# A change to a kernel

A Trainium2 kernel in raw Bass. Each change is traced through the code before it is run; then its result is given, and at the end why.

## The inputs

From the reference program:

~~~python
kernel_name = 'mk_seq_preln_d1_jaxref_r8_d914cf'
_drawn_inputs = setup_inputs
def setup_inputs(seed: int=0):
    np.random.seed(seed)
    _w = jnp.asarray
    def _L0_attn_setup():
        import jax, jax.numpy as jnp
        import numpy as np
        N_HEADS = 16
        HEAD_DIM = 64
        DIM = 128
        BATCH = 2
        SEQ = 256
        key = jax.random.key(seed)
        ks = jax.random.split(key, 6)
        hd = N_HEADS * HEAD_DIM
        scale_in = 1.0 / np.sqrt(DIM)
        scale_out = 1.0 / np.sqrt(hd)
        return {'x': jax.random.normal(ks[0], (BATCH, SEQ, DIM), dtype=jnp.float32), 'Wq': jax.random.normal(ks[1], (DIM, hd), dtype=jnp.float32) * scale_in, 'Wk': jax.random.normal(ks[2], (DIM, hd), dtype=jnp.float32) * scale_in, 'Wv': jax.random.normal(ks[3], (DIM, hd), dtype=jnp.float32) * scale_in, 'Wo': jax.random.normal(ks[4], (hd, DIM), dtype=jnp.float32) * scale_out, 'bo': jnp.zeros((DIM,), dtype=jnp.float32)}
    _L0_attn_in = _L0_attn_setup()
    def _L0_ffn_setup():
        import jax, jax.numpy as jnp
        import numpy as np
        NUM_EXPERTS = 160
        TOP_K = 8
        ROUTED_SCALE = 2.5
        HIDDEN = 128
        INTER = 64
        key = jax.random.key(seed)
        ks = jax.random.split(key, 7)
        B, S = (1, 256)
        return {'hidden_states': jax.random.normal(ks[0], (B, S, HIDDEN), dtype=jnp.float32), 'router_w': jax.random.normal(ks[1], (NUM_EXPERTS, HIDDEN), dtype=jnp.float32) * 0.02, 'expert_bias': jnp.zeros((NUM_EXPERTS,), dtype=jnp.float32), 'w_gate': jax.random.normal(ks[2], (NUM_EXPERTS, INTER, HIDDEN), dtype=jnp.float32) * 0.02, 'w_down': jax.random.normal(ks[3], (NUM_EXPERTS, HIDDEN, INTER), dtype=jnp.float32) * 0.02, 'w_gate_shared': jax.random.normal(ks[4], (INTER, HIDDEN), dtype=jnp.float32) * 0.02, 'w_down_shared': jax.random.normal(ks[5], (HIDDEN, INTER), dtype=jnp.float32) * 0.02}
    _L0_ffn_in = _L0_ffn_setup()
    _d = {'L0_attn_x': _L0_attn_in['x'], 'L0_attn_Wq': _L0_attn_in['Wq'], 'L0_attn_Wk': _L0_attn_in['Wk'], 'L0_attn_Wv': _L0_attn_in['Wv'], 'L0_attn_Wo': _L0_attn_in['Wo'], 'L0_attn_bo': _L0_attn_in['bo'], 'L0_ffn_router_w': _L0_ffn_in['router_w'], 'L0_ffn_expert_bias': _L0_ffn_in['expert_bias'], 'L0_ffn_w_gate': _L0_ffn_in['w_gate'], 'L0_ffn_w_down': _L0_ffn_in['w_down'], 'L0_ffn_w_gate_shared': _L0_ffn_in['w_gate_shared'], 'L0_ffn_w_down_shared': _L0_ffn_in['w_down_shared']}
    _x0 = _d['L0_attn_x']
    _d['L0_attn_x'] = jax.random.normal(jax.random.fold_in(jax.random.key(seed), 1), (16, 256, 128), dtype=_x0.dtype)
    del _x0
    return _d
def setup_inputs(seed=0):
    import zlib
    import numpy as np
    out = dict(_drawn_inputs(seed))
    spreads = {'L0_attn_bo': (0.0, 0.1), 'L0_ffn_expert_bias': (0.0, 0.578)}
    factors = {'L0_ffn_router_w': 3.685,
     'L0_ffn_w_gate': 3.522,
     'L0_ffn_w_down': 3.508,
     'L0_ffn_w_gate_shared': 3.117,
     'L0_ffn_w_down_shared': 3.07}
    for name, (base, spread) in spreads.items():
        noise = np.random.default_rng([zlib.crc32(name.encode()), seed]).standard_normal(out[name].shape)
        drawn = base * np.exp(spread * noise) if base else spread * noise
        out[name] = jnp.asarray(drawn.astype(out[name].dtype))
    for name, factor in factors.items():
        out[name] = (out[name] * factor).astype(out[name].dtype)
    return out
~~~

## The kernel

This version passes the check below. Parts that the changes do not touch are left out, as marked.

~~~python
import concourse.bass as bass
from concourse import mybir
from contextlib import ExitStack
F32 = mybir.dt.float32
F32R = mybir.dt.float32r
BF16 = mybir.dt.bfloat16
I32 = mybir.dt.int32
U32 = mybir.dt.uint32
ALU = mybir.AluOpType
ACT = mybir.ActivationFunctionType
AX = mybir.AxisListType
P = 128
B, SEQ, D = 16, 256, 128
H, DH = 16, 64
G = H // 2
T = B * SEQ
NT = T // P
TB = SEQ // P
E, INTER, TOPK = 160, 64, 8
ROUTED_SCALE = 2.5
EPS = 1e-5
NSTEP = B * G
HB = 64
NBLK = T * TOPK // HB + 2 * E
GB = 8
RW = GB * HB // P
RING = 4
YR = 4
W_EARLY, W_LATE = 5, 4
ACT_EARLY, ACT_LATE = 7, 28
E_LATE = 20
SEQ_BLK = SEQ * TOPK // HB
SEALED = B - 2
FRESH = E + SEALED * SEQ_BLK
COMBINE_FROM = 10
STORE_LAG = 5
NGRP = NBLK // GB
CLEAR = NBLK * HB // 1024
CLEAR_A = 22
BC = -(-NBLK // P)
TURNS = NGRP // RING
assert NGRP % RING == 0 and (TURNS - COMBINE_FROM) % YR == 0 and NT % YR == 0
assert (E + 2 * SEQ_BLK) * HB <= CLEAR_A * 1024 and CLEAR % 2 == 0 and CLEAR_A % 2 == 0
TILES_BY = [3 * j // 2 for j in range(TURNS - COMBINE_FROM + 1)]
assert RING * COMBINE_FROM >= (E + SEQ_BLK) // GB + RING and TURNS - COMBINE_FROM == B and TILES_BY[-1] % YR == 0
LEAD, LATE_RANKS, LATE_TABLE = 4, 3, 33
TILES = [0, 2, 1, 3, 4, 6, 5, 7]
SCAT = [1, 2, 1, 2, 2, 3, 3, 2]
SCAT_G = 1
WIN = 3
MARK = 2.0 ** 22
HALF_UP = 0.5 - 0.5 / HB
WIN_LATE = FRESH // P
TABLE_A = 3
assert sum(SCAT) == TB * TOPK and FRESH % (RING * GB) == 0
assert NBLK == FRESH + E + 2 * SEQ_BLK and WIN_LATE + WIN >= BC and TABLE_A <= WIN_LATE
def build(nc, x, wq, wk, wv, wo, bo, rwT, ebias, wgd, wgsT, wdsT, out):
    slot_x = nc.dram_tensor("slot_x", [NBLK * HB, D], F32).ap()
    block_y = nc.dram_tensor("block_y", [NBLK * HB, D], F32).ap()
    ffn_xT = nc.dram_tensor("ffn_xT", [B * D, SEQ], F32).ap()
    with ExitStack() as ctx:
        def sb(name, shape, dt=F32, at=ctx):
            return at.enter_context(nc.sbuf_tensor(name, shape, dt))
        def sem(name):
            return ctx.enter_context(nc.semaphore(name))
        def wait(eng, s, value):
            if not isinstance(value, int) or value > 0:
                eng.wait_ge(s, value)
        def copied_by_dve(n):
            if not isinstance(n, int):
                return W_LATE
            if n == 0:
                return 0
            return W_EARLY if n < ACT_EARLY else GB if n < ACT_LATE else W_LATE
        def act_copies(n):
            if not isinstance(n, int):
                return n - (ACT_LATE - ACT_EARLY)
            return min(n, ACT_EARLY) if n < ACT_LATE else n - (ACT_LATE - ACT_EARLY)
        held = {}
        def wait_apart(eng, s, value):
            if isinstance(value, int):
                wait(eng, s, value)
            else:
                eng.reg_mov(held[eng], value)
                eng.wait_ge(consts, 5)
                eng.wait_ge(s, held[eng])
# ... lines 87 to 99 left out
        with actx:
            def sa(name, shape, dt=F32):
                return sb(name, shape, dt, actx)
# ... lines 103 to 110 left out
            newest = sa("newest", [P, E])
            xn2T = sa("xn2T", [D, SEQ])
            z_sb = sa("z_sb", [P, TB, E])
            repl = sa("repl", [P, TB, E])
# ... lines 115 to 151 left out
            v_sb = sa("v_sb", [P, 2, TB, 2, P])
            p_sb = sa("p_sb", [P, 2, 2, TB, SEQ])
            pT_sb = sa("pT_sb", [P, 2, 2, TB, SEQ])
            oT_sb = sa("oT_sb", [P, 2, SEQ])
            negmax = sa("negmax", [P, 2, 2, TB])
            rowsum = sa("rowsum", [P, 2, 2, TB])
# ... lines 158 to 161 left out
            rs1 = sa("rs1", [P, TB])
            qk_sb = sa("qk_sb", [P, 2, 2, SEQ])
            xn1 = sa("xn1", [P, TB, D])
            xnT_hi = sa("xnT_hi", [D, SEQ], F32R)
            xnT_lo = sa("xnT_lo", [D, SEQ], F32R)
            wq_hi = sa("wq_hi", [D, H * DH], F32R)
            wq_lo = sa("wq_lo", [D, H * DH], F32R)
# ... lines 169 to 176 left out
        yg = sb("yg", [P, YR, TOPK, D])
        acc = sb("acc", [P, YR, D])
        xbT = sb("xbT", [D, 2, RW, P])
        h_b = sb("h_b", [P, 2, GB // 2, HB])
        y_b = sb("y_b", [P, 2, RW, D])
        w_b = sb("w_b", [P, RING, GB, INTER + D])
        xb = sb("xb", [P, RING, RW, D])
        blk_i = sb("blk_i", [P, NBLK], I32)
        tok_idx = sb("tok_idx", [P, 2, YR, TOPK], U32)
        w_all = sb("w_all", [P, E, INTER + D])
        xs = xn2_src[:].rearrange("p i d -> p (i d)")
        hs = x_res[0:INTER, NT:NT + TB, :].rearrange("p i d -> p (i d)")
        def bank(name, n=1, c=ctx):
            return c.enter_context(nc.psum_tensor(name, [P, n, 512], F32))
        psS = bank("psS", 2)
        psT = bank("psT", 2)
        psY = bank("psY")
        psVM = bank("psVM")
        psO = bank("psO")
        psA = bank("psA")
        consts = sem("consts")
        s = {}
        for name in """x0_in x_in wq_in wk_in wv_in c_in we_in zfill_a zfill_b yfill w_hi_ok w_lo_ok
                ln1_st ln1_ag ln1_ve ln1_rs ln1_xn xt_ps xt_hi xt_lo
                yq_ps qk_ok v_ps v_ok s_ps nm_ok p_ok ri_ok pn_ok pna_ok pnd_ok t_ps pt0_ok pt1_ok o_ps ot_ok ao_ps
                xb_ok x1_ok ln2_st ln2_ag ln2_ve ln2_rs ln2_xn x2t_ps x2t_ok x2_st xs_in seal_ok lg_ps z_ok ez_ok den_ok
                pr_ok top_ok rep_ok mask_ok rk_ps d_ok s8_ok su_ok xs_ok eo_ok ti_ok eq_ok eqw_ok
                wc_ok wi_ok wn_ok we_ok wr_ok scat scat_l
                b_ps b_dve b_pool tab_ok new_ok scan_ok fn_ok sh_ok mv_ok dq_ok pl_ok nw_ok st_ok bw_ok ow_ok le_ok fr_ok fx_ok
                be_ok pa_ok pb_ok pab_ok pcd_ok pc_ok pd_ok po_ok
                w_cp wa_cp xt2_ps xt2_ok g_ps h_ok y_ps y_ok
                idx_cp sh_ps hs_ok sho_ps shared_ok yw_ok y4_ok y2_ok ys_ok acc_ok""".split():
            s[name] = sem(name)
        ld = [sem(f"load{i}") for i in range(RING)]
        sty = [sem(f"store_y{i}") for i in range(2)]
        gat = [sem(f"gather{i}") for i in range(YR)]
        sto = [sem(f"store_out{i}") for i in range(YR)]
        def experts_of(eng, n, first=0, count=GB):
            _, chosen = nc.values_load_multi_w_load_instructions(
                blk_i[0:1, bass.ds(n * GB + first, count)], [eng.engine], min_val=0, max_val=E - 1,
                skip_runtime_bounds_check_because="the table holds min(expert, E - 1) of experts from 0")
            return chosen
        def live(b, g, lag, last=NSTEP):
            return not isinstance(b, int) or 0 <= G * b + g - lag < last
        def seq(b, lag):
            return not isinstance(b, int) or 0 <= b - lag < B
        def is_last(b, lag):
            return isinstance(b, int) and b - lag == B - 1
        def sequences(eng, body):
            body(0)
            body(1)
            body(2)
            body(3)
            with eng.Fori(4, B) as b:
                body(b)
            body(B)
            body(B + 1)
            body(B + 2)
        def heads(m, k):
            return m[:, k // 2 * 8 + k % 2:k // 2 * 8 + 8:2, :]
        def probs_transposed(eng, copy, h, g, u):
            wait(eng, s["t_ps"], 2 * u + h + 1)
            wait(eng, s["o_ps"], u - 1)
            copy(pT_sb[:, (g - 3) % 2, h].rearrange("p a t -> p (a t)"), psT[:, h, :]).then_inc(s[f"pt{h}_ok"], 1)
        block = ctx.enter_context(nc.Block())
        @block.sync
        def _(sp):
# ... lines 244 to 257 left out
            def cleared(rows, c, n):
                v = rows.rearrange("(c p k) d -> p c (k d)", p=P, k=8)
                return v[:, bass.ds(c, n), :], zero[:, :].unsqueeze(1).broadcast_to([P, n, 8 * D])
# ... lines 261 to 274 left out
            sp.wait_ge(s["v_ps"], G // 2 * B)
            sp.wait_ge(s["xt_lo"], B + 1)
            for i in range(E_LATE // 10):
                sp.dma_start(w_all[:, 10 * i:10 * i + 10], wgd[:, 10 * i:10 * i + 10]).then_inc(s["we_in"], 16)
# ... lines 279 to 281 left out
            def load_group(it, r, first):
                n = RING * it + r
                if not first:
                    sp.wait_ge(s["xt2_ps"], n - RING + 1)
                sp.dma_start(xb[:, r].rearrange("p k d -> p (k d)"),
                             xv[bass.ds(n, 1)].rearrange("o p f -> (o p) f")).then_inc(ld[r], 16)
            def store_y(n, par):
                sp.wait_ge(s["y_ok"], n + 1)
                sp.dma_start(yv[bass.ds(n, 1)].rearrange("o p f -> (o p) f"),
                             y_b[:, par].rearrange("p k d -> p (k d)")).then_inc(sty[par], 16)
            def turn(it, chunk=None):
                for r in range(RING):
                    load_group(it, r, False)
                    store_y(RING * it + (r - STORE_LAG), (r - STORE_LAG) % 2)
                if chunk is not None:
                    wait(sp, s["sh_ps"], chunk)
                    sp.dma_start(xs, xT[chunk]).then_inc(s["xs_in"], 16)
            xT = ffn_xT.rearrange("(b p) t -> b p t", p=D)
            ov = out.rearrange("b s d -> (b s) d").rearrange("(n p) d -> n p d", p=P)
            def store_out(n, r):
                sp.wait_ge(s["acc_ok"], n + 1)
                sp.dma_start(ov[bass.ds(n, 1)].rearrange("o p d -> (o p) d"), acc[:, r, :]).then_inc(sto[r], 16)
# ... lines 304 to 331 left out
        def _(pe):
            def split_product(dst, wsl, xsl, last):
                for n, (a, c) in enumerate(((0, 0), (0, 1), (1, 0))):
                    m = pe.matmul(dst, wsl[a], xsl[c], start=(n == 0), stop=(n == 2))
                if last is not None:
                    m.then_inc(last, 1)
            def scores(par):
                for qt in range(TB):
                    for h in range(2):
                        r = slice(h * DH, (h + 1) * DH)
                        m = pe.matmul(psS[:, h, qt * SEQ:(qt + 1) * SEQ], qk_sb[r, par, 0, qt * P:(qt + 1) * P],
                                      qk_sb[r, par, 1, :], start=True, stop=True)
                        if qt == TB - 1:
                            m.then_inc(s["s_ps"], 1)
            def body(b, steps=G):
                for g in range(steps):
                    step = G * b + g
                    if live(b, g, 0):
                        if g == 0:
                            wait(pe, s["xt_hi"], b + 1)
                            wait(pe, s["xt_lo"], b + 1)
                        wait(pe, s["qk_ok"], step)
                        cols = slice(g * P, (g + 1) * P)
                        for i, (hi, lo) in enumerate(((wq_hi, wq_lo), (wk_hi, wk_lo))):
                            split_product(psY[:, 0, i * SEQ:(i + 1) * SEQ], (hi[:, cols], lo[:, cols]),
                                          (xnT_hi[:], xnT_lo[:]), s["yq_ps"] if i == 1 else None)
                    if live(b, g, 3):
                        u = step - 3
                        for h in range(2):
# ... lines 361 to 363 left out
                            for qt in range(TB):
                                for kt in range(TB):
                                    m = pe.transpose(psT[:, h, kt * SEQ + qt * P:kt * SEQ + (qt + 1) * P],
                                                     p_sb[:, (g - 3) % 2, h, qt, kt * P:(kt + 1) * P], ident[:])
                            m.then_inc(s["t_ps"], 1)
                    if live(b, g, 4):
                        u = step - 4
                        wait(pe, s["ot_ok"], u + 1)
# ... lines 372 to 385 left out
                    if g == 1 and isinstance(b, int) and b == B:
                        pe.wait_ge(s["be_ok"], SEALED)
                        pe.wait_ge(s["qk_ok"], NSTEP)
                        table(psY[:, 0, :], 0, TABLE_A)
                    if g == 4 and seq(b, 1):
                        values_read(b, 2)
                        ffn_transposes(b)
                    if g == 6 and seq(b, 1):
                        values_read(b, 3)
                        logits(b)
                    if g == 6 and live(b, g, 0):
                        wait(pe, s["ot_ok"], step - 3)
                        input_transpose(b + 1)
                    if live(b, g, 1):
                        u = step - 1
                        wait(pe, s["qk_ok"], u + 1)
                        wait(pe, s["p_ok"], 4 * u)
                        scores((g - 1) % 2)
                    if live(b, g, 3):
                        u = step - 3
                        wait(pe, s["pt0_ok"], u + 1)
                        wait(pe, s["pt1_ok"], u + 1)
                        wait(pe, s["ot_ok"], u)
                        if g == 7 and live(b, g, 0):
                            wait(pe, s["xt_lo"], b + 2)
                        for kt in range(TB):
                            for h in range(2):
                                m = pe.matmul(psO[h * DH:(h + 1) * DH, 0, 0:SEQ],
                                              v_sb[:, (g - 3) // 2 % 2, kt, (g - 3) % 2, h * DH:(h + 1) * DH],
                                              pT_sb[:, (g - 3) % 2, h, kt, :], start=(kt == 0), stop=(kt == TB - 1))
                        m.then_inc(s["o_ps"], 1)
                    if g % 2 == 0 and live(b, g, 0):
                        values(b, g)
            def values(b, g):
                wait(pe, s["v_ok"], G // 2 * b + g // 2)
                if g == 0 and seq(b, 2):
                    wait(pe, s["d_ok"], b - 1)
                if g == 4 and seq(b, 1):
                    wait(pe, s["x2t_ok"], b)
                if g == 6 and seq(b, 1):
                    wait(pe, s["z_ok"], b)
                for i in range(TB):
                    r = slice(i * P, (i + 1) * P)
                    c = slice(g * P, (g + 2) * P)
                    split_product(psVM[:, 0, i * 2 * P:(i + 1) * 2 * P], (xnT_hi[:, r], xnT_lo[:, r]),
                                  (wv_hi[:, c], wv_lo[:, c]), s["v_ps"] if i == TB - 1 else None)
            def values_read(b, n):
                wait(pe, s["v_ok"], min(G // 2 * b + n, G // 2 * B) if isinstance(b, int) else G // 2 * b + n)
            def ffn_transposes(b):
                wait(pe, s["ln2_xn"], TB * b)
                for i in range(TB):
                    m = pe.transpose(psVM[:, 0, i * P:(i + 1) * P], xn2[:, i, :], ident[:])
                m.then_inc(s["x2t_ps"], 1)
            def logits(b):
                wait(pe, s["x2t_ok"], b)
                for i in range(TB):
                    m = pe.matmul(psVM[:, 0, i * E:(i + 1) * E], xn2T[:, i * P:(i + 1) * P], rw_sb[:],
                                  start=True, stop=True)
                m.then_inc(s["lg_ps"], 1)
            def ranks(ps):
                for i in range(TB):
                    o = ps[:, i * E:(i + 1) * E]
                    m = pe.matmul(o, tri[:], mask[:, i, :], start=True, stop=(i == 0))
                    for j in range(i):
                        m = pe.matmul(o, ones_bf[:], mask[:, j, :], start=False, stop=(j == i - 1))
                o = ps[:, TB * E:(TB + 1) * E]
                for j in range(TB):
                    m = pe.matmul(o, ones_bf[:], mask[:, j, :], start=(j == 0), stop=(j == TB - 1))
                m.then_inc(s["rk_ps"], 1)
            def table(ps, c0, c1):
                for c in range(c0, c1):
                    n = min(P, NBLK - c * P)
                    m = pe.matmul(ps[:, (c - c0) * P:(c - c0) * P + n], blk_e[:, c:c + 1].broadcast_to([P, P]), ident[:, 0:n],
                                  start=True, stop=True)
                m.then_inc(s["b_ps"], 1)
            def input_transpose(b):
                wait(pe, s["ln1_xn"], TB * (b + 1))
                for i in range(TB):
                    m = pe.transpose(psO[:, 0, SEQ + i * P:SEQ + (i + 1) * P], xn1[:, i, :], ident[:])
                m.then_inc(s["xt_ps"], 1)
            held[pe] = pe.alloc_register("pe_wait")
            pe.wait_ge(consts, 5)
# ... lines 468 to 475 left out
            def shared_hidden(n):
                pe.wait_ge(s["xs_in"], 16 * (n + 1))
                pe.matmul(psT[0:INTER, 1, 0:SEQ], wgs_sb[:], xs, start=True, stop=True).then_inc(s["sh_ps"], 1)
            def shared_out(n):
                for i in range(TB):
                    m = pe.matmul(psT[:, 0, i * P:(i + 1) * P], hs[:, i * P:(i + 1) * P], wds_sb[:], start=True, stop=True)
                m.then_inc(s["sho_ps"], 1)
            hidden = h_b[:].rearrange("p a k t -> p a (k t)")
            def hidden_place(i):
                c = i % 2 + 2 * (i // 4)
                return slice(i // 2 % 2 * INTER, (i // 2 % 2 + 1) * INTER), slice(c * HB, (c + 1) * HB)
            def transposes(it, r, n):
                par = r % 2
                pe.wait_ge(ld[r], 16 * (it + 1))
                wait(pe, s["xt2_ok"], n - 1)
                for i in range(RW):
                    m = pe.transpose(psT[:, par, i * P:(i + 1) * P], xb[:, r, i, :], ident[:])
                m.then_inc(s["xt2_ps"], 1)
            def gates(r, n, share=True):
                par = r % 2
                pe.wait_ge(s["xt2_ok"], n + 1)
                wait(pe, s["w_cp"], n)
                if share and copied_by_dve(n) < GB:
                    pe.wait_ge(s["wa_cp"], act_copies(n) + 1)
                wait(pe, s["h_ok"], n - 1)
                for i in TILES:
                    half, cols = hidden_place(i)
                    m = pe.matmul(psS[half, par, cols], w_b[:, RING - 1 - r, i, 0:INTER],
                                  xbT[:, par, :, i * P // GB:(i + 1) * P // GB], start=True, stop=True)
                m.then_inc(s["g_ps"], 1)
            def downs(r, n):
                par = r % 2
                ps = ((psY, psVM), (psO, psA))[par]
                wait_apart(pe, s["y_ok"], n - 1)
                wait_apart(pe, s["h_ok"], n + 1)
                for i in TILES:
                    half, cols = hidden_place(i)
                    m = pe.matmul(ps[i // 2 % 2][i % 2 * HB:(i % 2 + 1) * HB, 0, i // 4 * D:(i // 4 + 1) * D],
                                  hidden[half, par, cols], w_b[half, RING - 1 - r, i, INTER:], start=True, stop=True)
                m.then_inc(s["y_ps"], 1)
# ... lines 516 to 571 left out
        def _(act):
# ... lines 573 to 578 left out
            def body(b, steps=G):
                for g in range(steps):
                    step = G * b + g
                    if live(b, g, 0):
                        wait(act, s["yq_ps"], step + 1)
                        wait(act, s["s_ps"], 2 * (step - 1))
                        act.copy(qk_sb[:, g % 2].rearrange("p a t -> p (a t)"), psY[:, 0, :]).then_inc(s["qk_ok"], 1)
                    if live(b, g, 3):
                        for h in range(2):
                            probs_transposed(act, act.copy, h, g, step - 3)
                    if g % 2 == 1 and live(b, g, 0):
                        wait(act, s["v_ps"], G // 2 * b + g // 2 + 1)
                        wait(act, s["o_ps"], step - 3)
                        act.copy(v_sb[:, g // 2 % 2].rearrange("p t a d -> p (t a d)"), psVM[:, 0, :]).then_inc(s["v_ok"], 1)
                    if g == 4 and seq(b, 1):
                        ffn_input(b)
                    if live(b, g, 2):
                        u = step - 2
                        wait(act, s["ri_ok"], u + 1)
                        pq = p_sb[:, (g - 2) % 2, 1, 1, :]
                        act.activation(pq, pq, ACT.Copy, scale=rinv[:, (g - 2) % 2, 1, 1:2]).then_inc(s["pna_ok"], 1)
                    if live(b, g, 1):
                        u = step - 1
                        wait(act, s["t_ps"], 2 * u - 2)
                        wait(act, s["ri_ok"], u - 1)
                        for h in range(2):
                            wait(act, s["nm_ok"], 2 * u + h + 1)
                            for qt in range(TB):
                                act.activation(p_sb[:, (g - 1) % 2, h, qt, :], psS[:, h, qt * SEQ:(qt + 1) * SEQ], ACT.Exp,
                                               bias=negmax[:, (g - 1) % 2, h, qt:qt + 1], scale=1.0,
                                               accum_out=rowsum[:, (g - 1) % 2, h, qt:qt + 1]).then_inc(s["p_ok"], 1)
# ... lines 610 to 613 left out
            def ffn_input(b):
                wait(act, s["x2t_ps"], b)
                wait(act, s["lg_ps"], b - 1)
                wait(act, s["x2_st"], 16 * (b - 1))
                act.copy(xn2T[:], psVM[:, 0, 0:SEQ]).then_inc(s["x2t_ok"], 1)
            def keep_input(b):
                wait(act, s["x2t_ok"], b)
                act.dma_start(ffn_xT.rearrange("(b p) t -> b p t", p=D)[bass.ds(b - 1, 1)].rearrange("o p t -> (o p) t"),
                              xn2T[:]).then_inc(s["x2_st"], 16)
            def exponentials(b):
                wait(act, s["z_ok"], b)
                act.activation(z_sb[:], z_sb[:], ACT.Exp, scale=-1.0).then_inc(s["ez_ok"], 1)
# ... lines 626 to 630 left out
            def shared(n):
                act.wait_ge(s["sh_ps"], n + 1)
                wait(act, s["sho_ps"], n)
                act.activation(hs, psT[0:INTER, 1, 0:SEQ], ACT.Silu).then_inc(s["hs_ok"], 1)
            def evac(r, n):
                par = r % 2
                act.wait_ge(s["xt2_ps"], n + 1)
                wait(act, s["g_ps"], n - 1)
                act.copy(xbT[:, par].rearrange("p a t -> p (a t)"), psT[:, par, :]).then_inc(s["xt2_ok"], 1)
            def silu(r, n):
                par = r % 2
                act.wait_ge(s["g_ps"], n + 1)
                wait(act, s["y_ps"], n - 1)
                act.activation(h_b[:, par].rearrange("p k t -> p (k t)"), psS[:, par, 0:GB // 2 * HB],
                               ACT.Silu).then_inc(s["h_ok"], 1)
            def outputs(r, n, first):
                par = r % 2
                act.wait_ge(s["y_ps"], n + 1)
                if not first:
                    act.wait_ge(sty[par], 8 * (n - par))
                for k in range(2):
                    m = act.copy(y_b[:, par, k::2, :], ((psY, psVM), (psO, psA))[par][k][:, 0, 0:RW // 2 * D].rearrange("p (a d) -> p a d", d=D))
                m.then_inc(s["y_ok"], 1)
            def weights_of(r, n):
                first = copied_by_dve(n)
                for i, e in enumerate(experts_of(act, n, first, GB - first), first):
                    m = act.copy(w_b[:, RING - 1 - r, i, :], w_all[:, bass.ds(e, 1), :].rearrange("p o i -> p (o i)"))
                m.then_inc(s["wa_cp"], 1)
# ... lines 659 to 700 left out
        def _(pool):
# ... lines 702 to 711 left out
            def inverse_deviation(b, which, mv, ve, rs):
                wait_apart(pool, s[which + "_ag"], b + 1)
                pool.tensor_scalar(ve[:], mv[:, :, 1], EPS, 1.0, ALU.add, ALU.mult).then_inc(s[which + "_ve"], 1)
                wait(pool, s[which + "_ve"], b + 1)
                pool.tensor_tensor(rs[:], ve[:], half[:], ALU.pow).then_inc(s[which + "_rs"], 1)
# ... lines 717 to 730 left out
            def body(b):
                for g in range(G):
                    step = G * b + g
                    if live(b, g, 2):
                        u = step - 2
                        wait_apart(pool, s["ri_ok"], u + 1)
# ... lines 737 to 740 left out
                    if g == 1 and seq(b, 2) and not is_last(b, 2):
                        wait_apart(pool, s["ln2_xn"], TB * (b - 1))
                        wait_apart(pool, s["scat"], 16 * TB * TOPK * (b - 2))
                        pool.tensor_scalar(xn2_src[:], xn2[:], 1.0, 1.0, ALU.mult, ALU.mult).then_inc(s["xs_ok"], 1)
                    if g == 2 and live(b, g, 0):
                        if isinstance(b, int) and b == 0:
                            pool.wait_ge(s["c_in"], 16 * (4 + 2 * TB))
                        wait(pool, s["ln1_xn"], TB * (b + 1))
                        xr = x_res[:, bass.ds(b * TB, TB), :]
                        pool.tensor_tensor(xr, xr, bo_sb[:], ALU.add).then_inc(s["xb_ok"], 1)
                    if g == 3 and seq(b, 1):
                        inverse_deviation(b - 1, "ln2", mv2, ve2, rs2)
                    scatter(b, g)
                    if g == 4 and live(b, g, 0):
                        inverse_deviation(b + 1, "ln1", mv1, ve1, rs1)
            def scatter(b, g):
                k = (g - SCAT_G) % G
                lag = 2 if g >= SCAT_G else 3
                if k < len(SCAT) and seq(b, lag):
                    last = is_last(b, lag)
                    if k == 0:
# ... lines 762 to 767 left out
                    late = isinstance(b, int) and b - lag >= SEALED
                    k0 = sum(SCAT[:k])
                    for n in range(k0, k0 + SCAT[k]):
                        i, j = n // TOPK, n % TOPK
                        pool.indirect_dma_start(slot_x, bass.IndirectOffsetOnAxis(ap=slot_u[:, int(last), i, j:j + 1], axis=0),
# ... lines 773 to 778 left out
            def slots_of(n, par):
                pool.tensor_copy(tok_idx[:, par], pos_u[:, bass.ds(n, YR), :]).then_inc(s["idx_cp"], 1)
# ... lines 781 to 793 left out
            def gathers(q, par, last):
                for r in range(YR):
                    gather(YR * q + r, YR // TB * q + r // TB, par, r)
                    if r == YR - 1 and not last:
                        slots_of(YR * q + YR, 1 - par)
                if not last:
                    wait_apart(pool, s["idx_cp"], q + 2)
# ... lines 801 to 805 left out
                for par in range(2):
                    gathers(2 * i + par, par, False)
            gathers(NT // YR - 2, 0, False)
            gathers(NT // YR - 1, 1, True)
        @block.vector
        def _(dve):
            def ln_stats(b, which, st, mv):
                if which == "ln2":
                    wait_apart(dve, s["x1_ok"], b + 1)
                for i in range(TB):
                    src = x_res[:, bass.ds(b * TB + i, 1), :].rearrange("p o d -> p (o d)")
                    m = dve.bn_stats(st[:, i, :], src)
                m.then_inc(s[which + "_st"], 1)
                wait_apart(dve, s[which + "_st"], b + 1)
                for i in range(TB):
                    m = dve.bn_aggr(mv[:, i, :], st[:, i, :])
                m.then_inc(s[which + "_ag"], 1)
            def ln_apply(b, which, dst, mv, rs):
                wait(dve, s[which + "_rs"], b + 1)
                for i in range(TB):
                    src = x_res[:, bass.ds(b * TB + i, 1), :].rearrange("p o d -> p (o d)")
                    dve.tensor_scalar(dst[:, i, :], src, mv[:, i, 0:1], rs[:, i:i + 1], ALU.subtract,
                                      ALU.mult).then_inc(s[which + "_xn"], 1)
            def input_split(b):
                wait(dve, s["xt_ps"], b + 1)
                wait(dve, s["v_ps"], G // 2 * b)
                wait(dve, s["yq_ps"], G * b)
                dve.tensor_copy(xnT_hi[:], psO[:, 0, SEQ:2 * SEQ]).then_inc(s["xt_hi"], 1)
                wait(dve, s["xt_hi"], b + 1)
                dve.tensor_tensor(xnT_lo[:], psO[:, 0, SEQ:2 * SEQ], xnT_hi[:].bitcast(F32), ALU.subtract).then_inc(s["xt_lo"], 1)
            held[dve] = dve.alloc_register("dve_wait")
            dve.wait_ge(s["x0_in"], 16)
            ln_stats(0, "ln1", st1, mv1)
            ln_apply(0, "ln1", xn1, mv1, rs1)
            input_split(0)
            dve.wait_ge(s["w_hi_ok"], 1)
            dve.scalar_tensor_tensor(out=wq_lo[:], in0=wq_sb[:], scalar=DH ** -0.5, in1=wq_hi[:].bitcast(F32), op0=ALU.mult,
                                     op1=ALU.subtract).then_inc(s["w_lo_ok"], 1)
            dve.wait_ge(s["w_hi_ok"], 2)
            dve.tensor_tensor(wk_lo[:], wk_sb[:], wk_hi[:].bitcast(F32), ALU.subtract).then_inc(s["w_lo_ok"], 1)
            dve.wait_ge(s["w_hi_ok"], 3)
            dve.tensor_tensor(wv_lo[:], wv_sb[:], wv_hi[:].bitcast(F32), ALU.subtract).then_inc(s["w_lo_ok"], 1)
            dve.wait_ge(consts, 5)
            dve.wait_ge(s["b_pool"], 10)
            dve.tensor_copy(blk_num[:], blk_num_i[:]).then_inc(s["b_dve"], 1)
            dve.wait_ge(s["b_dve"], 1)
            def biased(b):
                wait(dve, s["lg_ps"], b)
                wait(dve, s["den_ok"], b - 1)
                dve.tensor_tensor(z_sb[:], psVM[:, 0, 0:TB * E].rearrange("p (i e) -> p i e", i=TB), eb_sb[:],
                                  ALU.add).then_inc(s["z_ok"], 1)
            def best(b):
                n = b
                wait(dve, s["ez_ok"], n)
                wait(dve, s["ti_ok"], n - 1)
                dve.tensor_scalar(score[:], z_sb[:], -1.0, -1.0, ALU.mult, ALU.add).then_inc(s["den_ok"], 1)
                wait_apart(dve, s["den_ok"], n)
                for i in range(TB):
                    m = dve.max(top_s[:, i, :], score[:, i, :])
                m.then_inc(s["top_ok"], 1)
            def choose(b):
                n = b
                wait_apart(dve, s["top_ok"], n)
                for i in range(TB):
                    m = dve.match_replace(repl[:, i, :], top_s[:, i, :], score[:, i, :], 0.0)
                m.then_inc(s["rep_ok"], 1)
                wait(dve, s["rep_ok"], n)
                wait(dve, s["rk_ps"], n - 1)
                dve.tensor_tensor(mask[:], score[:], repl[:], ALU.not_equal).then_inc(s["mask_ok"], 1)
            def row(t, n):
                return t[:].unsqueeze(1).broadcast_to([P, n, E])
            def seal():
                dve.wait_ge(s["st_ok"], 3 * SEALED)
                dve.tensor_scalar(room[:], ones_row[:], -HALF_UP, None, ALU.mult).then_inc(s["seal_ok"], 1)
                dve.tensor_scalar(n_taken[:], ones_row[:, 0:1], float(FRESH), None, ALU.mult).then_inc(s["seal_ok"], 1)
            def distances(b, ps):
                n = b - 1
                wait(dve, s["rk_ps"], n)
                wait(dve, s["st_ok"], 3 * (n - 1))
                if isinstance(b, int) and b == SEALED + 2:
                    dve.wait_ge(s["seal_ok"], 2)
                dve.scalar_tensor_tensor(out=d[:], in0=ps[:, 0:(TB + 1) * E].rearrange("p (i e) -> p i e", i=TB + 1),
                                         scalar=1.0 / HB, in1=row(room, TB + 1), op0=ALU.mult,
                                         op1=ALU.subtract).then_inc(s["d_ok"], 1)
            def new_blocks(b):
                n = b - 1
                wait(dve, s["d_ok"], n)
                dve.tensor_scalar(nb_new[:], d[:, TB, :], 1.5 * 2.0 ** 23, -1.5 * 2.0 ** 23, ALU.add, ALU.add).then_inc(s["new_ok"], 1)
                dve.tensor_tensor(placed[:], d[:, 0:TB, :], row(last_blk, TB), ALU.add).then_inc(s["dq_ok"], 1)
                wait(dve, s["new_ok"], n)
                dve.tensor_tensor_scan(taken[:], ones_row[:], nb_new[:], n_taken[:, 0:1], ALU.mult, ALU.add).then_inc(s["scan_ok"], 1)
                wait(dve, s["scan_ok"], n)
                dve.tensor_tensor(first_new[:], taken[:], nb_new[:], ALU.subtract).then_inc(s["fn_ok"], 1)
            def slot_numbers(b):
                n = b - 1
                wait(dve, s["fn_ok"], n)
                dve.tensor_tensor(shift[:], first_new[:], last_blk[:], ALU.subtract).then_inc(s["sh_ok"], 1)
                wait(dve, s["sh_ok"], n)
                dve.scalar_tensor_tensor(out=moved[:], in0=d[:, 0:TB, :], scalar=MARK / HB + HALF_UP, in1=row(shift, TB),
                                         op0=ALU.is_ge, op1=ALU.mult).then_inc(s["mv_ok"], 1)
                dve.tensor_tensor(room[:], nb_new[:], d[:, TB, :], ALU.subtract).then_inc(s["st_ok"], 1)
                wait(dve, s["mv_ok"], n)
                wait(dve, s["dq_ok"], n)
                dve.tensor_tensor(placed[:], placed[:], moved[:], ALU.add).then_inc(s["pl_ok"], 1)
            def best_slots(b):
                n = b - 1
                wait_apart(dve, s["pl_ok"], n)
                for i in range(TB):
                    m = dve.max(slot8[:, i, :], placed[:, i, :])
                m.then_inc(s["s8_ok"], 1)
                wait(dve, s["s8_ok"], n)
                if not is_last(b, 2):
                    wait(dve, s["scat"], 16 * TB * TOPK * (b - 2))
                dve.tensor_scalar(slot_u[:, int(is_last(b, 2))], slot8[:], -(MARK / HB + HALF_UP), float(HB), ALU.add, ALU.mult).then_inc(s["su_ok"], 1)
            def new_state(b):
                n = b - 1
                dve.scalar_tensor_tensor(out=newest[:], in0=nb_new[:], scalar=0.5, in1=taken[:], op0=ALU.is_gt,
                                         op1=ALU.mult).then_inc(s["nw_ok"], 1)
                wait(dve, s["nw_ok"], n)
                dve.tensor_tensor(last_blk[:], last_blk[:], newest[:], ALU.max).then_inc(s["st_ok"], 1)
                dve.tensor_copy(n_taken[:], taken[:, E - 1:E]).then_inc(s["st_ok"], 1)
            def chosen(b):
                n = b - 1
                for i in range(TB):
                    m = dve.max_index(e_of[:, i, :], slot8[:, i, :], placed[:, i, :])
                m.then_inc(s["eo_ok"], 1)
            def output_rows(b):
                n = b - 1
                slot = slot_u[:, int(is_last(b, 2))]
                wait(dve, s["su_ok"], n)
                dve.tensor_scalar(row_a[:], slot, 3, 6, ALU.bitwise_and, ALU.logical_shift_left).then_inc(s["pa_ok"], 1)
                dve.tensor_scalar(row_b[:], slot, 7, 3, ALU.logical_shift_right, ALU.bitwise_and).then_inc(s["pb_ok"], 1)
                dve.tensor_scalar(row_c[:], slot, 2, 256, ALU.logical_shift_left, ALU.bitwise_and).then_inc(s["pc_ok"], 1)
                dve.tensor_scalar(row_d[:], slot, 0xFE3C, None, ALU.bitwise_and).then_inc(s["pd_ok"], 1)
                wait(dve, s["pa_ok"], n)
                wait(dve, s["pb_ok"], n)
                dve.tensor_tensor(row_a[:], row_a[:], row_b[:], ALU.bitwise_or).then_inc(s["pab_ok"], 1)
                wait(dve, s["pc_ok"], n)
                wait(dve, s["pd_ok"], n)
                dve.tensor_tensor(row_c[:], row_c[:], row_d[:], ALU.bitwise_or).then_inc(s["pcd_ok"], 1)
                wait(dve, s["pab_ok"], n)
                wait(dve, s["pcd_ok"], n)
                dve.tensor_tensor(pos_u[:, bass.ds((b - 2) * TB, TB), :], row_a[:], row_c[:], ALU.bitwise_or).then_inc(s["po_ok"], 1)
            def best_places(b):
                for i in range(TB):
                    m = dve.max_index(top_i[:, i, :], top_s[:, i, :], score[:, i, :])
                m.then_inc(s["ti_ok"], 1)
            def blocks(b):
                n = b - 1
                late = isinstance(b, int) and b - 2 >= SEALED
                first = bass.ds(WIN_LATE if late else (b - 2) // 4, WIN)
                dve.tensor_copy(blk_w[:], blk_num[:, first]).then_inc(s["bw_ok"], 1)
                wait(dve, s["be_ok"], n - 1)
                dve.tensor_copy(old_w[:], blk_e[:, first]).then_inc(s["ow_ok"], 1)
                wait(dve, s["bw_ok"], n)
                for c in range(WIN):
                    m = dve.tensor_scalar(le[:, c, :], taken[:], blk_w[:, c:c + 1], None, ALU.is_le, ALU.add,
                                          accum_out=found[:, c:c + 1])
                m.then_inc(s["le_ok"], 1)
                wait(dve, s["ow_ok"], n)
                dve.tensor_scalar(free[:], old_w[:], E - 0.5, None, ALU.is_gt).then_inc(s["fr_ok"], 1)
                wait(dve, s["fr_ok"], n)
                wait(dve, s["le_ok"], n)
                dve.scalar_tensor_tensor(out=fix[:], in0=found[:], scalar=-float(E), in1=free[:], op0=ALU.add,
                                         op1=ALU.mult).then_inc(s["fx_ok"], 1)
                wait(dve, s["fx_ok"], n)
                dve.tensor_tensor(blk_e[:, first], old_w[:], fix[:], ALU.add).then_inc(s["be_ok"], 1)
            def inverses(b):
                dve.reciprocal(top_w[:], top_s[:]).then_inc(s["pr_ok"], 1)
# ... lines 975 to 995 left out
            def table(ps, c0, c1):
                cols = slice(c0 * P, min(c1 * P, NBLK))
                dve.tensor_scalar(blk_i[:, cols], ps[:, 0:cols.stop - cols.start], float(E - 1), None,
                                  ALU.min).then_inc(s["tab_ok"], 1)
            def ffn_norm(b):
                wait(dve, s["x2t_ps"], b - 1)
                wait(dve, s["xs_ok"], b - 1)
                ln_apply(b - 1, "ln2", xn2, mv2, rs2)
            def body(b, steps=G):
                for g in range(steps):
                    step = G * b + g
                    if g == 4 and seq(b, 1):
                        ffn_norm(b)
                    if live(b, g, 2):
                        u = step - 2
                        wait(dve, s["p_ok"], 4 * u + 4)
                        wait(dve, s["pn_ok"], 2 * u - 2)
                        wait(dve, s["pna_ok"], u - 1)
                        dve.reciprocal(rinv[:, (g - 2) % 2], rowsum[:, (g - 2) % 2]).then_inc(s["ri_ok"], 1)
                        wait(dve, s["ri_ok"], u + 1)
                        pq = p_sb[:, (g - 2) % 2, 0, 0, :]
                        dve.tensor_scalar(pq, pq, rinv[:, (g - 2) % 2, 0, 0:1], None, ALU.mult).then_inc(s["pnd_ok"], 1)
                    if g == 7 and live(b, g, 0):
                        input_split(b + 1)
                    if seq(b, 2):
                        if g == 0:
                            if isinstance(b, int) and b == SEALED + 2:
                                seal()
                            distances(b, psVM[:, 0, :])
                        if g == 1:
                            slot_numbers(b)
                            if isinstance(b, int) and b == B:
                                dve.wait_ge(s["b_ps"], 1)
                                table(psY[:, 0, :], 0, TABLE_A)
                        if g == 2:
                            new_state(b)
                            chosen(b)
                        if g == 5:
                            inverses(b)
                            weights(b)
                    if seq(b, 1):
                        if g == 3:
                            wait(dve, s["ao_ps"], G * b)
                            wait(dve, s["xb_ok"], b)
                            xr = x_res[:, bass.ds((b - 1) * TB, TB), :]
                            dve.tensor_tensor(xr, psA[:, 0, 0:SEQ].rearrange("p (i d) -> p i d", i=TB), xr, ALU.add).then_inc(s["x1_ok"], 1)
                            ln_stats(b - 1, "ln2", st2, mv2)
                        if g == 6:
                            if isinstance(b, int) and b == 1:
                                dve.wait_ge(s["c_in"], 16 * (4 + 2 * TB))
                            biased(b)
                        if g == 7:
                            best(b)
                    if g == 4 and live(b, g, 0):
                        if isinstance(b, int) and b == 0:
                            dve.wait_ge(s["x_in"], 16)
                        ln_stats(b + 1, "ln1", st1, mv1)
                    if g == 5 and live(b, g, 0):
                        wait(dve, s["xt_ps"], b + 1)
                        ln_apply(b + 1, "ln1", xn1, mv1, rs1)
                    if live(b, g, 1):
                        u = step - 1
                        wait(dve, s["p_ok"], 4 * u - 4)
                        for h in range(2):
                            wait(dve, s["s_ps"], 2 * u + h + 1)
                            dve.tensor_reduce(negmax[:, (g - 1) % 2, h, :], psS[:, h, :].rearrange("p (i k) -> p i k", i=TB),
                                              AX.X, ALU.max, negate=True).then_inc(s["nm_ok"], 1)
                    if live(b, g, 3):
                        u = step - 3
                        wait(dve, s["o_ps"], u + 1)
                        wait(dve, s["ao_ps"], u - 1)
                        dve.tensor_copy(oT_sb[:, (g - 3) % 2, :], psO[:, 0, 0:SEQ]).then_inc(s["ot_ok"], 1)
                    if seq(b, 2):
                        if g == 0:
                            new_blocks(b)
                        if g == 1:
                            best_slots(b)
                        if g == 2:
                            best_places(b)
                        if g == 4:
                            blocks(b)
                        if g == 6:
                            output_rows(b)
                    if g == 7 and seq(b, 1):
                        choose(b)
            for b in range(4):
                body(b)
            with dve.Fori(4, B) as b:
                body(b)
            body(B, 4)
            def shared(n):
                dve.wait_ge(s["sho_ps"], n + 1)
                xr = x_res[:, bass.ds(TB * n, TB), :]
                dve.tensor_tensor(xr, psT[:, 0, 0:SEQ].rearrange("p (i d) -> p i d", i=TB), xr, ALU.add).then_inc(s["shared_ok"], 1)
            def weights_of(r, n, first, share=True):
                chosen_experts = experts_of(dve, n, 0, copied_by_dve(n) if share else GB)
                if not first:
                    dve.wait_ge(s["y_ps"], n - RING + 1)
                for i, e in enumerate(chosen_experts):
                    m = dve.tensor_copy(w_b[:, RING - 1 - r, i, :], w_all[:, bass.ds(e, 1), :].rearrange("p o i -> p (o i)"))
                m.then_inc(s["w_cp"], 1)
            def combine(n, q, r):
                dve.wait_ge(gat[r], 16 * TOPK * (q + 1))
                w = wE_res[:, bass.ds(n, 1), :].rearrange("p o k -> p (o k)").unsqueeze(2).broadcast_to([P, TOPK, D])
                dve.tensor_tensor(yg[:, r], yg[:, r], w, ALU.mult).then_inc(s["yw_ok"], 1)
                dve.wait_ge(s["yw_ok"], n + 1)
                dve.tensor_tensor(yg[:, r, 0:4], yg[:, r, 0:4], yg[:, r, 4:8], ALU.add).then_inc(s["y4_ok"], 1)
# ... lines 1103 to 1111 left out
            def turn(it, chunk=None, share=True):
                for r in range(RING):
                    weights_of(r, RING * it + r, False, share)
                    if r == 2 and chunk is not None:
                        shared(chunk)
            def group(n):
                weights_of(n % RING, n, n < RING)
# ... lines 1119 to 1166 left out
_OUTS = [((B, SEQ, D), "float32")]
def kernel(**inputs):
# ... lines 1169 to 1173 left out
    given = {
        "x": pre["x"], "Wq": pre["Wq"], "Wk": pre["Wk"], "Wv": pre["Wv"], "Wo": pre["Wo"], "bo": pre["bo"],
        "rwT": pre["router_w"].T, "ebias": pre["expert_bias"],
        "wgd": _np.concatenate([pre["w_gate"].transpose(2, 0, 1),
                                _np.tile(pre["w_down"].transpose(2, 0, 1), (2, 1, 1))], axis=2),
# ... lines 1179 to 1182 left out
    for name, a in given.items():
        a = _np.ascontiguousarray(a)
        arrays[f"in_{name}_dram"] = a
        args.append(nc.dram_tensor(f"in_{name}_dram", a.shape, _mybir.dt.from_np(a.dtype), kind="ExternalInput").ap())
    for i, (shape, dtype) in enumerate(_OUTS):
        dt = _mybir.dt.from_np(_np.dtype(dtype))
        args.append(nc.dram_tensor(f"out_{i}_dram", shape, dt, kind="ExternalOutput").ap())
# ... lines 1190 to 1193 left out
~~~

## The check

Each version is built for the chip and then run in the instruction-level simulator with its race detector on. The run must end, and the outputs must be finite and agree with the reference within bounds. A version can fail by a data race, a semaphore race, a deadlock, NaN or inf, wrong values, a read of memory that it has not written, or a refusal by the build. The simulator fills memory that was never written with NaN and refuses most reads of bytes that still belong to an earlier tile.

## Change 1, to the kernel above

~~~diff
--- before.py
+++ after.py
@@ -45,7 +45,7 @@
 assert RING * COMBINE_FROM >= (E + SEQ_BLK) // GB + RING and TURNS - COMBINE_FROM == B and TILES_BY[-1] % YR == 0
 LEAD, LATE_RANKS, LATE_TABLE = 4, 3, 33
 TILES = [0, 2, 1, 3, 4, 6, 5, 7]
-SCAT = [1, 2, 1, 2, 2, 3, 3, 2]
+SCAT = [2, 2, 2, 2, 2, 2, 2, 2]
 SCAT_G = 1
 WIN = 3
 MARK = 2.0 ** 22
@@ -406,8 +406,6 @@
                         wait(pe, s["pt0_ok"], u + 1)
                         wait(pe, s["pt1_ok"], u + 1)
                         wait(pe, s["ot_ok"], u)
-                        if g == 7 and live(b, g, 0):
-                            wait(pe, s["xt_lo"], b + 2)
                         for kt in range(TB):
                             for h in range(2):
                                 m = pe.matmul(psO[h * DH:(h + 1) * DH, 0, 0:SEQ],
~~~

### Trace

1. Hunks.
 - Hunk 1: `SCAT` becomes eight 2s. It touches how many `indirect_dma_start` calls to `slot_x` Pool issues per step, the indices into `xn2_src` and `slot_u`, and `scat`/`scat_l` timing.
 - Hunk 2: PE loses `wait(pe, s["xt_lo"], b + 2)` at g = 7, ahead of the matmuls into `psO[..., 0, 0:SEQ]`. It touches bank psO, shared with DVE's `input_split`.

2. Hunk 1, counts. The assert `sum(SCAT) == TB * TOPK` gives 16 = 2 · 8. In `scatter`, `k = (g - SCAT_G) % G`: g = 1 gives k = 0, n = 0, 1; g = 4 gives k = 3, n = 6, 7; g = 7 gives k = 6, n = 12, 13; the next body's g = 0 gives k = 7, n = 14, 15. The old cumulative counts were 1, 3, 4, 6, 8, 11, 14, 16; the new ones are 2, 4, ..., 16. Each n from 0 to 15 still occurs once, with i = n // 8 in 0..1 and j in 0..7.

3. Hunk 1, order. Could an earlier scatter meet unwritten indices? One `best_slots` instruction writes every column of `slot_u` and posts `su_ok` once, so column n = 1 is as ready as n = 0. The entry waits under `if k == 0` are left out, but they precede both. Reuse of `xn2_src` waits for `scat` at 16·16·(b − 2), and reuse of `slot_u` by DVE has the same total. At b = 4 that is 512, the full count of two sequences, independent of the split. The last body, b = B + 2 = 18 at g = 0, has lag 3, so `seq(18, 3)` is true and k = 7 issues n = 14, 15. Nothing is lost; this closes.

4. Hunk 2, who uses psO. One bank is `[P, 1, 512]` fp32. Columns 0..255 hold the attention output (`psO[h * DH:(h + 1) * DH, 0, 0:SEQ]`). Columns 256..511 hold `input_transpose(b + 1)`, written by PE at g = 6. At g = 7 DVE runs `input_split(b + 1)`: `tensor_copy(xnT_hi[:], psO[:, 0, SEQ:2 * SEQ])`, then a `tensor_tensor` reading the same columns and posting `xt_lo`. Addresses are disjoint from the attention output, but the bank and all four quadrants are common. The Trainium skill's PSUM page says that two engines accessing the same bank and quadrant at once collide, even at disjoint columns.

5. Do the remaining waits order the g = 7 matmuls after that read? Trip b = 0, step = 7, u = 4. DVE's `input_split(1)` waits `xt_ps` 2, `v_ps` 4 and `yq_ps` 8. The eighth `yq_ps` is posted by PE's q/k products at the head of this same g = 7, so the DVE read cannot begin before PE is already in g = 7. PE then continues with the transposes for u = 4, scores for u = 6, and the psO matmuls.

6. The PE waits in between:
 - `ot_ok` 4: the copy of output 3, posted by DVE at g = 6, before `input_split`.
 - `p_ok` 24 before scores: ACT's exponentials of step 5, which need `nm_ok` up to 12, posted by DVE at g = 6.
 - `qk_ok` 7 and 8: ACT copies, needing `yq_ps` 8 and `s_ps` 12, no g = 7 DVE work.
 - `pt0_ok`, `pt1_ok` 5: ACT's `probs_transposed`, needing `t_ps` and `o_ps` 3 only.

 ACT's own earlier queue, step 6 exponentials aside, comes from g = 6: `ri_ok` 5 and `nm_ok` 12. In ACT's g = 7 the copies precede its `ri_ok` 6 wait. No printed link reaches `xt_lo` 2 or `xt_hi` 2.

7. Could the omitted waits close it? Three lines before the transposes and part of PE's projection/rank section are left out. The transpose operands for u = 4 were normalised at g = 6 (`pnd_ok` 5 comes from DVE's g = 6), which needs nothing later. The next printed `xt_lo` wait is at g = 0 of body b + 1, value b + 2, after the matmuls in question. The removed line was the printed edge from DVE's second read to the matmul.

8. Middle trip b = 8, g = 7: the same relations hold with step = 71: `input_split(9)` waits `yq_ps` 72, and PE needs `ot_ok` 68. The last live trip, b = 15, has the same unguarded pair at g = 7. By contrast `input_transpose` waits `ot_ok` at step − 3, protecting DVE's read of columns 0..255 from writes to 256..511: bank-level ordering is kept elsewhere in this code.

9. Values: `start=True` clears only bits, not the transposed data, and no address overlaps, so wrong numbers are not the direct route. Removing a wait adds no cycle. The scatter split closes with its total of 16. The forecast is an unordered PE write against DVE reads in bank psO at g = 7, reported as a PSUM bank conflict; the residual doubt is the omitted PE lines.

Verdict before the run: it fails with a data race (chance of passing: 8 in 100).

### Result

The version failed with a data race.

~~~text
PsumBankConflict: PSUM bank conflict (core 0): PE WRITE(psO) and the earlier DVE READ(psO) both use PSUM bank 6, partitions 0-31, and nothing orders them: the earlier instruction is DVE instruction #48 and engine PE is only synchronized with DVE instructions through #44.
Prior Instruction I-7491 : DVE TensorTensor wait:S[xt_hi]>=2 out=[dt.float32r@xnT_lo_set:[[256, 128], [1, 256]]] in=[dt.float32@psO_set+256:[[512, 128], [1, 256]], dt.float32@xnT_hi_set:[[256, 128], [1, 256]]] op=AluOpType.subtract  update:S[xt_lo]++1
Current Instruction I-902 :  PE Matmult wait:S[ot_ok]>=4 out=[dt.float32@psO_set:[[512, 64], [1, 256]]] in=[dt.float32@pT_sb_set:[[2048, 128], [1, 256]], dt.float32@v_sb_set:[[1024, 128], [1, 64]]] start_tensor_calc=True stop_tensor_calc=False tile_size=(128, 64) tile_position=(0, 0) 
~~~

## Trying a fix

Steps 5 and 9 found this fault. DVE instruction #48, the `tensor_tensor` of `input_split(1)`, waits `xt_hi` 2 and reads psO; the PE matmul into psO waits only `ot_ok` 4, which reaches DVE #44. The repair restores the `xt_lo` wait at g = 7.

~~~diff
--- before.py
+++ after.py
@@ -407,4 +407,6 @@
                         wait(pe, s["pt1_ok"], u + 1)
                         wait(pe, s["ot_ok"], u)
+                        if g == 7 and live(b, g, 0):
+                            wait(pe, s["xt_lo"], b + 2)
                         for kt in range(TB):
                             for h in range(2):
~~~

`xt_lo` reaches b + 2 only after the second read of `input_split(b + 1)`, so the psO matmuls at g = 7 follow both DVE reads. The wait stood in the passing kernel, and its `yq_ps` requirement is met earlier in PE's g = 7, so it adds no cycle. The even `SCAT` stays, with sum 16. The remaining risk is a left-out wait under `if k == 0` or a count tied to the first scatter of one transfer. Chance of passing: 90 in 100.

The patched version passed the check.

The run confirms that the restored wait clears the message and, since only hunk 1 still differs from the passing kernel, that the even `SCAT` split passes. It was not run on a chip. The patch cures the fault and gives up hunk 2: the g = 7 matmuls again wait for `input_split(b + 1)`. `ot_ok` 4 is the wait that the message prints on the matmul itself; PE's waits for `pt0_ok` 5 and `pt1_ok` 5 stand before it and reach no later DVE read.

## Why change 1 failed

The deciding rule is on the Trainium skill's PSUM page: two engines must not touch one bank × quadrant at once, whatever the columns; the check enforces it as an ordering. Before the change, PE's wait for `xt_lo` at b + 2 protected these lines. A chip is exposed too: the page reports `PSUM_COLLISION` and mostly wrong data for the colliding reader, though whether the two overlap in time here was not run.

The trace in hindsight. The forecast before the first run was right, by the right cause. Steps 4 to 6 decided it.

Step 6 is false in "`qk_ok` 7 and 8": at step 7 PE waits `qk_ok` 7 at the head and `u + 1` = 7 before scores, never 8 there. That copy, of step 6, needs `yq_ps` 7 and `s_ps` 10, not "`yq_ps` 8 and `s_ps` 12". The 8 and 12 belong to the step 7 copy, which precedes `pt0_ok` 5 in ACT's queue; the conclusion stands.

Step 7's doubt about left-out PE lines is settled: the message finds nothing ordering the pair. Step 3 leans on left-out entry waits under `if k == 0`; the patched version keeps the new `SCAT` and passes, which bears out its conclusion.

To carry over. When a wait before a matmul is removed, list every other engine's access to the same PSUM bank and quadrants, disjoint columns included, and check that each is still ordered before or after the matmul. Here `ot_ok` covered one reader of psO and not the later one.
